# A change to a kernel

A Trainium2 kernel in raw Bass. Each change is traced through the code before it is run; then its result is given, and at the end why.

## The inputs

From the reference program:

~~~python
kernel_name = 'mk_perceiver_d1_seqx_r4_063c63'
~~~

The reference program's inputs, by name, type and shape:

~~~text
x: float32 [4, 256, 256]
ctx_1024: float32 [4, 4096, 256]
mask_BxS2_bf0: bool [4, 4096]
L0_xattn_Wq: float32 [256, 256]
L0_xattn_bq: float32 [256]
L0_xattn_Wkv: float32 [256, 512]
L0_xattn_bkv: float32 [512]
L0_xattn_Wout: float32 [256, 256]
L0_xattn_bout: float32 [256]
L0_attn_Wq: float32 [256, 256]
L0_attn_Wk: float32 [256, 256]
L0_attn_Wv: float32 [256, 256]
L0_attn_Wo: float32 [256, 256]
L0_attn_W_gamma: float32 [16]
L0_attn_b_gamma: float32 [16]
L0_attn_W_lambda: float32 [16]
L0_attn_b_lambda: float32 [16]
L0_ffn_gate_w: float32 [8, 256]
L0_ffn_wg: float32 [8, 128, 256]
L0_ffn_wu: float32 [8, 128, 256]
L0_ffn_wd: float32 [8, 256, 128]
L0_ffn_sg: float32 [128, 256]
L0_ffn_su: float32 [128, 256]
L0_ffn_sd: float32 [256, 128]
~~~

## The kernel

This version passes the check below. Parts that the changes do not touch are left out, as marked.

~~~python
from contextlib import ExitStack
import concourse.bass as bass
import concourse.mybir as mybir
from concourse.bass import ds
F32 = mybir.dt.float32
F32R = mybir.dt.float32r
BF16 = mybir.dt.bfloat16
U8 = mybir.dt.uint8
ALU = mybir.AluOpType
ACT = mybir.ActivationFunctionType
AX = mybir.AxisListType
P = 128
B, T, D = 4, 256, 256
S = 4096
H, HD = 16, 16
NC = D // P
NQ = T // P
NT = B * NQ
CH = 512
NCH = S // CH
KT = S // P
ROWS = 6 * HD
UNITS = 8
TASKS = 16
HPB = 4
LEAD = 22
SCALE = HD ** -0.5
LN_EPS = 1e-5
NORM_EPS2 = 1e-24
E, F = 8, 128
WEIGHTS_LOADED = 12 * 16
KEY_STATS = 10
K_PARTS = (0, 0, 0, 1, 1, 2)
Q_PARTS = (2, 1, 0, 1, 0, 0)
CTXT = 4
LAG = 3
HALF = S // 2
LAST = S - CH
FIRST = list(range(8)) + [16, 17] + list(range(8, 16)) + list(range(18, 22))
EARLY_TASKS = {5: [(), (), (0, 1), (1, 2), (2, 3)], 6: [(3, 4), (4, 5), (5, 6), (6, 7)],
               7: [(7, 8), (), (8, 9), (), (9, 10)], 9: [(), (10, 13), (13, 16)], 10: [(), (16, 18)]}
SECOND, THIRD, SPARE = 10, 16, 18
ROW_LOADS = (1 + 6) * 16
FIRST_LOADS = ROW_LOADS + 6 * 16
LOADS = 12 * 16
SPLIT_PASSES = [(w, t, c) for c in range(NC) for w, t in ((0, 0), (0, 1), (1, 0))]
def build(nc, x, ctx_, mask, Wq, bq, Wkv, bkv, Wout, bout, Aq, Ak, Av, Ao, W_g, b_g, W_l, b_l,
          gate_w, wg, wu, wd, sg, su, sd, out):
    with ExitStack() as top:
        sems = {}
        def sem(name):
            if name not in sems:
                sems[name] = top.enter_context(nc.semaphore(name))
            return sems[name]
        def sb(name, shape, dt=F32, scope=top):
            return scope.enter_context(nc.sbuf_tensor(name, shape, dt))
        ps = top.enter_context(nc.psum_tensor("ps", [P, 8, 512], F32))
        rho_dram = nc.dram_tensor("rho_scratch", [B, H, T], F32)
# ... lines 59 to 73 left out
        wkv = [sb(f"wkv_{n}", [P, NC, 2 * D], F32R, scope=loop) for n in ("high", "low")]
# ... lines 75 to 116 left out
        xn2 = sb("xn2", [P, NT, D], scope=rec)
        xn2T = sb("xn2T", [P, NC, B * T], scope=rec)
        k_sb = sb("k_sb", [P, NT, D], scope=rec)
        kk = sb("kk", [P, NT, D], scope=rec)
        kkb = [sb(f"kkb{i}", [P, NQ, D], scope=rec) for i in range(2)]
        ksq = xn2
        sm = {n: sb("sm_" + n, [P, NT * H], scope=rec)
              for n in ("ss", "ks", "rn", "t", "kbar", "ug", "ul", "eg", "el", "den", "rho", "kscale")}
        rhoT = sb("rhoT", [NT * H, P], scope=rec)
        starts = sb("starts", [P, HPB, T + P], scope=rec)
        rows = [sb(f"rows{i}", [P, H, T + P], scope=rec) for i in range(2)]
        dec = [sb(f"dec{i}", [P, HPB, T + P], scope=rec) for i in range(4)]
        qd = [sb(f"qd{i}", [P, HPB, T], scope=rec) for i in range(4)]
        vT = [sb(f"vT{i}", [P, T], scope=rec) for i in range(2)]
        yT = sb("yT", [P, H // HPB, B * T], scope=rec)
        rec.close()
        moe = ExitStack()
        wraw = [sb(f"wraw{i}", [P, 3, D], scope=moe) for i in range(2)]
        wT = [sb(f"wT{i}", [P, 3, D], scope=moe) for i in range(2)]
        g_raw = sb("g_raw", [E, D], scope=moe)
        gT = sb("gT", [P, NC, E], scope=moe)
        xn3 = sb("xn3", [P, NT, D], scope=moe)
        xn3T = sb("xn3T", [P, NC, B * T], scope=moe)
        lower = sb("lower", [P, E, E], scope=moe)
        lg = sb("lg", [P, NT, E], scope=moe)
        pr = sb("pr", [P, NT, E], scope=moe)
        mx8 = sb("mx8", [P, NT], scope=moe)
        sum8 = sb("sum8", [P, NT], scope=moe)
        ahead = sb("ahead", [P, NT, E, E], scope=moe)
        tie = sb("tie", [P, NT, E, E], scope=moe)
        rank = sb("rank", [P, NT, E], scope=moe)
        cw = sb("cw", [P, E, NT], scope=moe)
        cwe = [sb(f"cwe{i}", [P, NT], scope=moe) for i in range(2)]
        silu = [sb(f"silu{i}", [P, 512], scope=moe) for i in range(2)]
        hT = [sb(f"hT{i}", [P, B * T], scope=moe) for i in range(2)]
        moe.close()
        K_LOADED = 3 * LOADS + LOADS // 2
        def first_bank(n):
            return (4 if n >= SPARE else 6) + n % 2
        def early_range(c, place):
            at = EARLY_TASKS.get(c, [])
            return range(*at[place]) if place < len(at) and at[place] else range(0)
        def context_parts(c):
            return ctxT[c % CTXT], ctxT_low[c % CTXT]
        def context_bank(c):
            return 4 if c == 0 else 0
        def value_bank(c, pair):
            return (0 if c == NCH - 1 else 4) + pair
        block = top.enter_context(nc.Block())
        AHEAD = 27
        NCK = 2 * NCH
        @block.sync
        def _(sp):
            sp.dma_start(x_sb[:, :, :], x.rearrange("b (q p) d -> p (b q) d", p=P)).then_inc(sem("x_loaded"), 16)
            loads = [
# ... lines 172 to 178 left out
                (mask_u8[:, :, :], mask.rearrange("b (c k) -> c b k", k=P)),
            ] + [(gl_bc[:, i, :], w.partition_broadcast(P)) for i, w in enumerate((W_g, b_g, W_l, b_l))]
            for dst, src in loads:
                sp.dma_start(dst, src, allow_slow_non_contiguous=dst.shape[-1] == 2).then_inc(sem("weights_loaded"), 16)
            assert len(loads) * 16 == WEIGHTS_LOADED
            ctx_v = ctx_.rearrange("b (c t p) d -> p (b c) t d", p=P, t=4)
            with sp.Fori(0, B) as b:
                def key_rows(h, lo, hi, done):
                    slot, g, p0 = h % 4, h // 8, HD * (h % 8)
                    for r, part in enumerate(K_PARTS):
                        sp.dma_start(kslot[slot][r * HD:(r + 1) * HD, lo:hi], kp[p0:p0 + HD, g, part, lo:hi]).then_inc(done, 16)
                def query_rows(h, done):
                    slot, g, p0 = h % 4, h // 8, HD * (h % 8)
                    for r, part in enumerate(Q_PARTS):
                        sp.dma_start(qslot[slot][r * HD:(r + 1) * HD, :], qp[p0:p0 + HD, g, part, ds(b * T, T)]).then_inc(done, 16)
                def load_values(h):
                    if h < 2:
                        sp.wait_ge(sem("v_evacuated"), b * NCK + NCK)
                    else:
                        sp.wait_ge(sem("pv_done"), b * (H * UNITS) + (h - 1) * UNITS + 2)
                    sp.dma_start(vslot[h % 2][:, :, :], vall[:, h, :, :]).then_inc(sem(f"v_loaded{h % 2}"), 16)
# ... lines 200 to 249 left out
            def load_expert(i, buf, g3, u3, d3):
                sp.wait_ge(sem("w_transposed"), i + 1)
                done = sem(f"w_loaded{buf}")
                sp.dma_start(wraw[buf][:, 0, :], g3).then_inc(done, 16)
                sp.dma_start(wraw[buf][:, 1, :], u3).then_inc(done, 16)
                sp.dma_start(wraw[buf][:, 2, :].rearrange("p (c f) -> p c f", c=NC),
                             d3.rearrange("(c p) f -> p c f", p=P)).then_inc(done, 16)
# ... lines 257 to 269 left out
        def _(pool):
# ... lines 271 to 280 left out
            def inverse_root(name):
                pool.wait_ge(sem(name + "_var"), 1)
                pool.tensor_tensor(rstd[:, :], veps[:, :], mhalf[:, :], ALU.pow).then_inc(sem(name + "_root"), 1)
# ... lines 284 to 296 left out
            with pool.Fori(0, B) as b:
                for c in range(NCH):
                    cols = slice(c * CH, (c + 1) * CH)
                    for g in range(2):
                        pool.wait_ge(sem("k_mid"), b * NCK + (2 * c + g + 1))
                        if c or g:
                            pool.wait_ge(sem("k_low"), b * NCK + (2 * c + g))
                        pool.tensor_tensor(kp[:, g, 2, cols], r1[g][:, :], kp[:, g, 1, cols], ALU.subtract).then_inc(sem("k_low"), 1)
                def split_max(Hn, par):
                    pool.wait_ge(sem("nm_ready"), Hn + 3)
                    pool.wait_ge(sem("mt_transposed"), Hn + 1)
                    pool.sem_inc(sem("pool_past"), 1)
                    part = sem("mt_parts")
                    pool.tensor_copy(mt[:, par, :, 1], nm[:, par, :]).then_inc(part, 1)
                    pool.wait_ge(part, Hn * 4 + 9)
                    pool.tensor_tensor(nmr[:, :], nm[:, par, :], mt[:, par, :, 1], ALU.subtract).then_inc(part, 1)
                    pool.wait_ge(part, Hn * 4 + 10)
                    pool.sem_inc(sem("pool_past"), 1)
                    pool.tensor_copy(mt[:, par, :, 2], nmr[:, :]).then_inc(part, 1)
                    pool.wait_ge(part, Hn * 4 + 11)
                    pool.tensor_tensor(mt[:, par, :, 3], nmr[:, :], mt[:, par, :, 2], ALU.subtract).then_inc(part, 1)
                with pool.Fori(0, H // 2) as g:
                    for k in range(2):
                        split_max(b * H + (g * 2 + k), k)
            pool.wait_ge(sem("loop_done"), 1)
            pool.memset(starts[:, :, :], 0.0).then_inc(sem("starts0"), 1)
            pool.wait_ge(sem("starts0"), 1)
            for part, w in ((starts[:, :, 0:T], T), (starts[:, :, T:T + P], P)):
                pool.affine_select(out=part, in_=part, compare_op=ALU.not_equal, fill=1.0, base=0,
                                   pattern=[[0, HPB], [-1, w]], channel_multiplier=1).then_inc(sem("starts_ready"), 1)
            inverse_root("ln2")
            inverse_root("ln3")
            pool.wait_ge(sem("x2_ready"), 4)
            pool.memset(lower[:, :, :], 1.0).then_inc(sem("lower0"), 1)
            pool.wait_ge(sem("lower0"), 1)
            pool.affine_select(out=lower[:, :, :], in_=lower[:, :, :], compare_op=ALU.is_gt, fill=0.0, base=0,
                               pattern=[[1, E], [-1, E]], channel_multiplier=0).then_inc(sem("lower_ready"), 1)
        @block.tensor
        def _(pe):
            def transpose(dst, src, idt, **k):
                return pe.matmul(dst, src, idt, start=True, stop=True, is_transpose=True, **k)
            def transpose_all(name, src):
                if name == "on":
                    pe.wait_ge(sem("on_ready"), B)
                for c in range(NC):
                    for half in range(2):
                        for i in range(4):
                            t = half * 4 + i
                            if name != "on":
                                pe.wait_ge(sem(name + "_normed"), t + 1)
                            m = transpose(ps[:, 2 * c + half, i * P:(i + 1) * P], src[:, t, c * P:(c + 1) * P], ident[:, :])
                        m.then_inc(sem(name + "_turned"), 1)
            pe.sem_inc(sem("ctx_transposed"), 2)
            pe.sem_inc(sem("affinity"), 4)
            pe.sem_inc(sem("mixed"), 4)
            pe.sem_inc(sem("pv_done"), 2)
            pe.sem_inc(sem("accT_done"), 1)
            pe.sem_inc(sem("mt_transposed"), 2)
            pe.sem_inc(sem("w_transposed"), 2)
            pe.sem_inc(sem("down_done"), NT)
            pe.wait_ge(sem("ident_ready"), 2)
            transpose_all("ln1", sxn)
            pe.wait_ge(sem("ln1T_ready"), 4)
            pe.wait_ge(sem("weights_loaded"), WEIGHTS_LOADED)
            for g in range(2):
                for half in range(2):
                    i = 2 * g + half
                    for c in range(NC):
                        m = pe.matmul(ps[:, 4 + i, :], wq_sb[:, c, g * P:(g + 1) * P],
                                      sxnT[:, c, half * 512:(half + 1) * 512], start=c == 0, stop=c == NC - 1)
                    m.then_inc(sem("q_proj"), 1)
            pe.wait_ge(sem("wkv_low"), 1)
            def turn(b, c):
                pe.wait_ge(sem(f"ctx_loaded{c % 2}"), b * (8 * NCH) + 16 * (c // 2 + 1))
                if c:
                    pe.wait_ge(sem("ctxT_lows"), b * NCH + c)
                else:
                    pe.wait_ge(sem("max_read"), b * (H * TASKS) + 2)
                for dc in range(NC):
                    for t in range(4):
                        m = transpose(ps[:, context_bank(c) + dc, t * P:(t + 1) * P], ctx_raw[c % 2][:, t, dc * P:(dc + 1) * P], ident[:, :])
                m.then_inc(sem("ctx_transposed"), 1)
            def project_keys(b, c, early=None):
                pe.wait_ge(sem("ctxT_lows"), b * NCH + (c + 1))
                for g in range(2):
                    if c:
                        pe.wait_ge(sem("k_rest"), b * NCK + (2 * c - 1 + g))
                    for n, (wi, ti, dc) in enumerate(SPLIT_PASSES):
                        m = pe.matmul(ps[:, 2 + g, :], wkv[wi][:, dc, g * P:(g + 1) * P], context_parts(c)[ti][:, dc, :],
                                      start=n == 0, stop=n == len(SPLIT_PASSES) - 1)
                    m.then_inc(sem("k_proj"), 1)
                    if early:
                        early(c, 3 + g)
# ... lines 390 to 408 left out
                def max_product(H0, n, i, bank):
                    kc, qt = divmod(i % TASKS, NQ)
                    slot = (i // TASKS) % 4
                    pe.wait_ge(sem("max_read"), H0 * TASKS + (n + 1))
                    pe.matmul(ps[:, bank, :], qslot[slot][0:ROWS + 1, qt * P:(qt + 1) * P],
                              kslot[slot][0:ROWS + 1, kc * 512:(kc + 1) * 512], start=True, stop=True
                              ).then_inc(sem("s1_done"), 1)
# ... lines 416 to 428 left out
                def early_tasks(c, place):
                    for n in early_range(c, place):
                        first_tasks(n, n + 1)
# ... lines 432 to 439 left out
                def max_task(H0, i, g0):
                    hh, k = divmod(i, TASKS)
                    slot, turns = hh % 4, hh // 4
                    if k == 0 or i == LEAD:
                        if slot >= 2:
                            pe.wait_ge(sem(f"k_first{slot}"), b * ROW_LOADS + ROW_LOADS)
                        pe.wait_ge(sem(f"k_loaded{slot}"), b * K_LOADED + (g0 * LOADS + LOADS * turns + LOADS // 2))
                    max_product(H0, i, i, 4 + i % 2)
                def turn_max(H0, hh):
                    pe.wait_ge(sem("mt_parts"), H0 * 4 + (4 * hh + 12))
                    pe.wait_ge(sem("o_reduced"), H0 + (hh + 1))
                    bank = ps[96:100, 6 + hh % 2, 0:P].bitcast(BF16)
                    for qt in range(NQ):
                        m = transpose(bank[:, qt * P:(qt + 1) * P], mt[:, hh % 2, qt, :], identb[:, :], tile_position=(0, 96))
                    m.then_inc(sem("mt_transposed"), 1)
# ... lines 455 to 482 left out
                def weigh(H0, g0, s):
                    hh, u = divmod(s, UNITS)
                    pe.wait_ge(sem("exp_done"), H0 * UNITS + (s + 3))
                    if u == 0:
                        pe.wait_ge(sem("o_reduced"), H0 + (hh + 1))
                        pe.wait_ge(sem(f"v_loaded{hh % 2}"), b * (H * 8) + g0 * (HPB * 8) + 16 * (hh // 2 + 1))
                    for j in range(4):
                        m = pe.matmul(ps[32 * j:32 * j + HD + 1, 6 + hh % 2, 0:T], vslot[hh % 2][:, 4 * u + j, :],
                                      pT[s % 2][:, j, :], start=u == 0, stop=u == UNITS - 1, tile_position=(0, 32 * j))
                    m.then_inc(sem("pv_done"), 1)
# ... lines 493 to 513 left out
            def token_products(name, left, right, chunks):
                for t in range(NT):
                    for c in range(chunks):
                        m = pe.matmul(ps[:, 4 + t // 2, (t % 2) * D:(t % 2 + 1) * D], left[:, c, t * P:(t + 1) * P], right[:, c, :],
                                      start=c == 0, stop=c == chunks - 1)
                    if t % 2:
                        m.then_inc(sem(name), 1)
# ... lines 521 to 535 left out
            def project_queries(b, g):
                if not (g == 0 and isinstance(b, int) and b == 0):
                    pe.wait_ge(sem("rec_q_ready"), b * 2 + g)
                for i, w in enumerate((aqT, avT)):
                    for c in range(NC):
                        m = pe.matmul(ps[:, 0, i * T:(i + 1) * T], w[:, c, g * P:(g + 1) * P], xn2T[:, c, ds(b * T, T)],
                                      start=c == 0, stop=c == NC - 1)
                m.then_inc(sem("qv_proj"), 1)
# ... lines 544 to 558 left out
            def affinity_of(b, hg):
                o = 1 + 3 * (hg % 2)
                pe.wait_ge(sem("rec_q_ready"), b * 2 + (hg // 2 + 1))
                pe.wait_ge(sem("weighted"), b * 8 + (2 * hg + 6))
                for a in range(2):
                    pe.matmul(ps[:, o + a, :], vT[hg // 2][:, 0:P], qd[hg][:, 2 * a:2 * a + 2, :], start=True, stop=True)
                pe.matmul(ps[:, o + 2, :], vT[hg // 2][:, P:T], qd[hg][:, :, P:T], start=True, stop=True
                          ).then_inc(sem("affinity"), 1)
            def batch(b, kb, more=True):
                def mix(hg):
# ... lines 569 to 573 left out
                    for h in range(HPB):
                        col = slice((HPB * hg + h) * HD, (HPB * hg + h + 1) * HD)
                        pe.matmul(ps[32 * h:32 * h + HD, 7, 0:T], kkb[kb][:, 0, col], w[:, h, 0:T],
                                  start=True, stop=False, tile_position=(0, 32 * h))
# ... lines 578 to 588 left out
                mix(2)
                if more:
                    project_queries(b + 1, 1)
                    affinity_of(b + 1, 1)
                mix(3)
            affinity_of(0, 0)
            affinity_of(0, 1)
            with pe.Fori(0, B // 2 - 1) as b2:
                batch(b2 * 2, 0)
                batch(b2 * 2 + 1, 1)
            batch(B - 2, 0)
            batch(B - 1, 1, more=False)
            pe.wait_ge(sem("y_ready"), 4 * B + 1)
            pe.wait_ge(sem("weighted"), 8 * B + 8)
            token_products("y_proj", yT, aoT, H // HPB)
            def turn_weights(e, k, nth):
                pe.wait_ge(sem(f"w_loaded{k}"), nth)
                pe.wait_ge(sem("wT_ready"), e * 2 + 2)
                for i in range(2):
                    for c in range(NC):
                        transpose(ps[:, 0, (2 * i + c) * P:(2 * i + c + 1) * P], wraw[k][:, i, c * P:(c + 1) * P], ident[:, :])
                for c in range(NC):
                    m = transpose(ps[:, 1, c * P:(c + 1) * P], wraw[k][:, 2, c * P:(c + 1) * P], ident[:, :])
                m.then_inc(sem("w_transposed"), 1)
            def gate_up(e, k):
                pe.wait_ge(sem("wT_ready"), e * 2 + 3)
                for half in range(2):
                    pe.wait_ge(sem("h_ready"), e * 2 + (half + 1))
                    for i in range(2):
                        for c in range(NC):
                            m = pe.matmul(ps[:, 2 + 2 * half + i, :], wT[k][:, i, c * P:(c + 1) * P],
                                          xn3T[:, c, half * 512:(half + 1) * 512], start=c == 0, stop=c == NC - 1)
                    m.then_inc(sem("gu_done"), 1)
            def down(e, k):
                pe.wait_ge(sem("wT_ready"), e * 2 + 4)
                for t in range(NT):
                    pe.wait_ge(sem("h_ready"), e * 2 + (t // 4 + 3))
                    pe.wait_ge(sem("down_read"), e * NT + (t + 1))
                    pe.matmul(ps[:, 6 + t % 2, 0:D], hT[k][:, t * P:(t + 1) * P], wT[k][:, 2, :],
                              start=True, stop=True).then_inc(sem("down_done"), 1)
            def expert(e, k, turns, more=True):
                gate_up(e + 1, 1 - k)
                if more:
                    turn_weights(e + 2, k, turns * 48 + 96)
                down(e, k)
            turn_weights(0, 0, 48)
            pe.wait_ge(sem("gate_loaded"), 16)
            for c in range(NC):
                m = transpose(ps[:, 2, c * E:(c + 1) * E], g_raw[:, c * P:(c + 1) * P], ident[0:E, 0:E])
            m.then_inc(sem("gate_turned"), 1)
            pe.wait_ge(sem("gate_ready"), 1)
            pe.wait_ge(sem("wT_ready"), 4)
            transpose_all("ln3", xn3)
            pe.wait_ge(sem("ln3T_ready"), 4)
            gate_up(0, 0)
            for t in range(NT):
                for c in range(NC):
                    m = pe.matmul(ps[:, 6, t * E:(t + 1) * E], xn3T[:, c, t * P:(t + 1) * P], gT[:, c, :],
                                  start=c == 0, stop=c == NC - 1)
            m.then_inc(sem("logits"), 1)
            turn_weights(1, 1, 48)
            pe.wait_ge(sem("logits_read"), 1)
            with pe.Fori(0, E // 2 - 1) as e2:
                for k in range(2):
                    expert(e2 * 2 + k, k, e2)
            expert(E - 2, 0, E // 2 - 1)
            expert(E - 1, 1, E // 2 - 1, more=False)
            down(E, 0)
        @block.scalar
        def _(act):
            def copy(dst, src):
                return act.activation(dst, src, ACT.Copy)
            act.sem_inc(sem("exp_done"), 2)
            act.wait_ge(sem("weights_loaded"), WEIGHTS_LOADED)
            copy(wkv[0][:, :, :], wkv_sb[:, :, :]).then_inc(sem("wkv_high"), 1)
            act.sem_inc(sem("wT_ready"), 2)
            for i in range(4):
                act.wait_ge(sem("ln1_turned"), i + 1)
                copy(sxnT[:, i // 2, (i % 2) * 512:(i % 2 + 1) * 512], ps[:, i, :]).then_inc(sem("ln1T_ready"), 1)
            for i in range(4):
                g, half = divmod(i, 2)
                cols = slice(half * 512, (half + 1) * 512)
                act.wait_ge(sem("q_proj"), i + 1)
                act.activation(qp[:, g, 0, cols], ps[:, 4 + i, :], ACT.Identity, bias=bq_col[:, g:g + 1]).then_inc(sem("q_high"), 1)
                act.wait_ge(sem("q_rest"), i + 1)
                copy(qp[:, g, 1, cols], r1[i % 2][:, :]).then_inc(sem("q_mid"), 1)
            def evacuate(b, c):
                act.wait_ge(sem("ctx_transposed"), b * NCH + (c + 3))
                if c >= CTXT:
                    act.wait_ge(sem("v_proj"), b * NCK + 2 * (c - CTXT + 1))
                copy(ctxT[c % CTXT][:, :, :], ps[:, 0:2, :]).then_inc(sem("ctxT_ready"), 1)
            def key_parts(b, c):
                cols = slice(c * CH, (c + 1) * CH)
                for g in range(2):
                    act.wait_ge(sem("k_proj"), b * NCK + (2 * c + g + 1))
                    act.activation(kp[:, g, 0, cols], ps[:, 2 + g, :], ACT.Identity, bias=bk_col[:, g:g + 1]).then_inc(sem("k_high"), 1)
                for g in range(2):
                    act.wait_ge(sem("k_rest"), b * NCK + (2 * c + g + 1))
                    copy(kp[:, g, 1, cols], r1[g][:, :]).then_inc(sem("k_mid"), 1)
            evacuate(0, 1)
            key_parts(0, 0)
            def cross_attention(b, more=True):
                def values(c, pair):
                    act.wait_ge(sem("v_proj"), b * NCK + (2 * c + pair + 1))
                    kt = 4 * c + 2 * pair
                    copy(vall[:, :, kt:kt + 2, 0:HD].rearrange("p h k e -> p k h e"),
                         ps[:, value_bank(c, pair), :].rearrange("p (k h e) -> p k h e", k=2, h=H)).then_inc(sem("v_evacuated"), 1)
# ... lines 696 to 703 left out
                def qrow(H0, hh):
                    act.wait_ge(sem("mt_transposed"), H0 + (hh + 3))
                    copy(qslot[hh % 4][96:100, :], ps[96:100, 6 + hh % 2, 0:P].bitcast(BF16)).then_inc(sem("qrow_ready"), 1)
                def steps(H0, lo, hi, first=False, last=False):
                    for s in range(lo, hi):
# ... lines 709 to 715 left out
                        if u == 0 and not (first and hh == 0):
                            act.wait_ge(sem("pv_done"), H0 * UNITS + (s + 2))
                            act.wait_ge(sem("accT_done"), H0 + hh)
                            copy(accS[:, :], ps[:, 6 + (hh - 1) % 2, 0:T]).then_inc(sem("acc_copied"), 1)
                        if u == 6 and live and not (last and hh == HPB - 1):
                            qrow(H0, hh + 1)
# ... lines 722 to 732 left out
            cross_attention(B - 1, more=False)
            def turned(name, dst):
                for i in range(4):
                    act.wait_ge(sem(name + "_turned"), i + 1)
                    copy(dst[:, i // 2, (i % 2) * 512:(i % 2 + 1) * 512], ps[:, i, :]).then_inc(sem(name + "T_ready"), 1)
            turned("on", onT)
            for i, dst in enumerate((aqT, akT, avT)):
                act.wait_ge(sem("a_turned"), i + 1)
                copy(dst[:, :, :], ps[:, 4 + i, :].rearrange("p (c e) -> p c e", c=NC)).then_inc(sem("a_ready"), 1)
            turned("ln2", xn2T)
            for i in range(4):
                act.wait_ge(sem("rk_proj"), i + 1)
                pair = ps[:, 4 + i, :].rearrange("p (q e) -> p q e", q=2)
                copy(k_sb[:, 2 * i:2 * i + 2, :], pair).then_inc(sem("rk_ready"), 1)
                act.activation(ksq[:, 2 * i:2 * i + 2, :], pair, ACT.Square).then_inc(sem("rk_squared"), 1)
            def place(b, g):
                act.wait_ge(sem("qv_proj"), b * 2 + (g + 1))
                act.wait_ge(sem("affinity"), b * 4 + (2 * g + 2))
                for hg in (2 * g, 2 * g + 1):
                    for h in range(HPB):
                        r = HPB * (hg % 2) + h
                        act.activation(qd[hg][:, h, :], ps[:, 0, 0:T], ACT.Copy, scale=head_row[:, r:r + 1]).then_inc(sem("q_placed"), 1)
                copy(vT[g][:, :], ps[:, 0, T:2 * T]).then_inc(sem("rec_q_ready"), 1)
            def key_batch(b, kb):
                act.wait_ge(sem("mixed"), b * 4 + 1)
                copy(kkb[kb][:, :, :], kk[:, ds(b * NQ, NQ), :]).then_inc(sem("kkb_ready"), 1)
            def mixed(b, hg):
                act.wait_ge(sem("mixed"), b * 4 + (hg + 5))
                copy(yT[:, hg, ds(b * T, T)], ps[:, 7, 0:T]).then_inc(sem("y_ready"), 1)
            def batch(b, kb, more=True):
                mixed(b, 0)
                if more:
                    place(b + 1, 0)
                mixed(b, 1)
                mixed(b, 2)
                if more:
                    place(b + 1, 1)
                    key_batch(b + 1, 1 - kb)
                mixed(b, 3)
# ... lines 772 to 777 left out
            act.activation(sm["el"][:, :], sm["ul"][:, :], ACT.Exp).then_inc(sem("gate_exp"), 1)
            act.wait_ge(sem("rho_turned"), 1)
            copy(rhoT[:, :], ps[:, 3, 0:P]).then_inc(sem("rhoT_ready"), 1)
            place(0, 1)
            act.wait_ge(sem("ao_turned"), 1)
            copy(aoT[:, :, :], ps[:, 1:3, :].rearrange("p b (c e) -> p (b c) e", c=2)).then_inc(sem("aoT_ready"), 1)
            act.sem_inc(sem("y_ready"), 1)
            act.wait_ge(sem("kk_ready"), 1)
            key_batch(0, 0)
            with act.Fori(0, B // 2 - 1) as b2:
                batch(b2 * 2, 0)
                batch(b2 * 2 + 1, 1)
            batch(B - 2, 0)
            batch(B - 1, 1, more=False)
            def weights(e, k, reused=True):
                act.wait_ge(sem("w_transposed"), e + 3)
                if reused:
                    act.wait_ge(sem("gu_done"), e * 2 - 2)
                copy(wT[k][:, 0:2, :], ps[:, 0, :].rearrange("p (i f) -> p i f", i=2)).then_inc(sem("wT_ready"), 1)
                if reused:
                    act.wait_ge(sem("down_done"), e * NT)
                copy(wT[k][:, 2, :], ps[:, 1, 0:D]).then_inc(sem("wT_ready"), 1)
            def gates(e):
                for half in range(2):
                    act.wait_ge(sem("gu_done"), e * 2 + (half + 1))
                    act.wait_ge(sem("h_ready"), e * 2 + (half + 1))
                    act.activation(silu[half][:, :], ps[:, 2 + 2 * half, :], ACT.Silu).then_inc(sem("silu_done"), 1)
            weights(0, 0, reused=False)
            act.wait_ge(sem("gate_turned"), 1)
            copy(gT[:, :, :], ps[:, 2, 0:NC * E].rearrange("p (c e) -> p c e", c=NC)).then_inc(sem("gate_ready"), 1)
            turned("ln3", xn3T)
            gates(0)
            weights(1, 1, reused=False)
            act.wait_ge(sem("lg_shifted"), 1)
            act.activation(pr[:, :, :], lg[:, :, :], ACT.Exp).then_inc(sem("lg_exp"), 1)
            with act.Fori(0, E // 2 - 1) as e2:
                for k in range(2):
                    gates(e2 * 2 + (k + 1))
                    weights(e2 * 2 + (k + 2), k)
            gates(E - 1)
            weights(E, 0)
            gates(E)
        @block.vector
        def _(dve):
            def statistics(name, src, tiles):
                for t in tiles:
                    dve.bn_stats(stats[:, t, :], src[:, t, :]).then_inc(sem(name + "_stats"), 1)
            def normalise(name, n, src, dst, base):
                dve.wait_ge(sem(name + "_stats"), base * n + n)
                dve.sem_inc(sem("dve_past"), 1)
                for t in range(n):
                    dve.bn_aggr(mv[:, t, :], stats[:, t, :]).then_inc(sem(name + "_aggr"), 1)
                dve.wait_ge(sem(name + "_aggr"), base * n + n)
                dve.tensor_scalar(veps[:, 0:n], mv[:, 0:n, 1], LN_EPS, None, ALU.add).then_inc(sem(name + "_var"), 1)
                refine(name, rstd[:, 0:n], veps[:, 0:n], newt[:, 0:n], base)
                for t in range(n):
                    dve.tensor_scalar(dst[:, t, :], src[:, t, :], mv[:, t, 0:1], rstd[:, t:t + 1], ALU.subtract,
                                      ALU.mult).then_inc(sem(name + "_normed"), 1)
            def refine(name, y, v, tmp, base):
                step = sem(name + "_newton")
                dve.wait_ge(sem(name + "_root"), base + 1)
                dve.tensor_tensor(tmp, y, y, ALU.mult).then_inc(step, 1)
                dve.wait_ge(step, base * 4 + 1)
                dve.tensor_tensor(tmp, tmp, v, ALU.mult).then_inc(step, 1)
                dve.wait_ge(step, base * 4 + 2)
                dve.tensor_scalar(tmp, tmp, -0.5, 1.5, ALU.mult, ALU.add).then_inc(step, 1)
                dve.wait_ge(step, base * 4 + 3)
                dve.tensor_tensor(y, y, tmp, ALU.mult).then_inc(step, 1)
                dve.wait_ge(step, base * 4 + 4)
            dve.sem_inc(sem("max_read"), 2)
            dve.sem_inc(sem("nm_ready"), 2)
            dve.sem_inc(sem("o_reduced"), 2)
            dve.sem_inc(sem("h_ready"), 2)
# ... lines 851 to 856 left out
            dve.wait_ge(sem("wkv_high"), 1)
            dve.tensor_tensor(wkv[1][:, :, :], wkv_sb[:, :, :], wkv[0][:, :, :], ALU.subtract).then_inc(sem("wkv_low"), 1)
            dve.wait_ge(sem("ln1_normed"), NT)
            dve.tensor_tensor(x_sb[:, :, :], x_sb[:, :, :], bout_bc[:, :].unsqueeze(1).broadcast_to([P, NT, D]),
                              ALU.add).then_inc(sem("xb_ready"), 1)
            dve.tensor_scalar(mrow[:, :, :], mask_u8[:, :, :], -3e38, 10.0, ALU.mult, ALU.mult).then_inc(sem("mask_ready"), 1)
            for i in range(4):
# ... lines 864 to 866 left out
                dve.scalar_tensor_tensor(out=r1[i % 2][:, :], in0=ps[:, 4 + i, :], scalar=bq_col[:, g:g + 1],
                                         in1=qp[:, g, 0, cols], op0=ALU.add, op1=ALU.subtract).then_inc(sem("q_rest"), 1)
                dve.wait_ge(sem("q_mid"), i + 1)
                dve.wait_ge(sem("q_rest"), i + 1)
                dve.tensor_tensor(qp[:, g, 2, cols], r1[i % 2][:, :], qp[:, g, 1, cols], ALU.subtract).then_inc(sem("q_low"), 1)
            dve.wait_ge(sem("q_rest"), 4)
            dve.wait_ge(sem("q_low"), 4)
            dve.memset(ps[:, 6:8, :], 0.0).then_inc(sem("acc_zero"), 1)
            def context_low(b, c):
                high, low = context_parts(c)
                turned = ps[:, context_bank(c):context_bank(c) + 2, :]
                if c == 0:
                    dve.wait_ge(sem("ctx_transposed"), b * NCH + 3)
                    dve.tensor_copy(high[:, :, :], turned).then_inc(sem("ctxT_ready"), 1)
                dve.wait_ge(sem("ctxT_ready"), b * NCH + (c + 1))
                dve.tensor_tensor(low[:, :, :], turned, high[:, :, :], ALU.subtract).then_inc(sem("ctxT_lows"), 1)
            def key_rest(b, c, g):
                cols = slice(c * CH, (c + 1) * CH)
                dve.wait_ge(sem("k_high"), b * NCK + (2 * c + g + 1))
                if c:
                    dve.wait_ge(sem("k_low"), b * NCK + (2 * c - 1 + g))
                dve.scalar_tensor_tensor(out=r1[g][:, :], in0=ps[:, 2 + g, :], scalar=bk_col[:, g:g + 1],
                                         in1=kp[:, g, 0, cols], op0=ALU.add, op1=ALU.subtract).then_inc(sem("k_rest"), 1)
            def first_chunk(b):
                context_low(b, 1)
                key_rest(b, 0, 0)
                key_rest(b, 0, 1)
            context_low(0, 0)
            first_chunk(0)
            def cross_attention(b, more=True):
                def max_read(H0, n, i, bank):
                    hh, k = divmod(i, TASKS)
                    kc, qt = divmod(k, NQ)
                    par = hh % 2
                    if k == 0:
                        dve.wait_ge(sem("nm_ready"), H0 + (hh + 1))
                    dve.wait_ge(sem("s1_done"), H0 * TASKS + (n + 1))
                    dve.tensor_reduce(pm[:, par, qt, kc:kc + 1], ps[:, bank, :], AX.X, ALU.max).then_inc(sem("max_read"), 1)
                    if k == TASKS - 1:
                        dve.wait_ge(sem("max_read"), H0 * TASKS + (n + 3))
                        dve.wait_ge(sem("mt_parts"), H0 * 4 + (hh * 4 + 4))
                        dve.tensor_reduce(nm[:, par, :], pm[:, par, :, :], AX.X, ALU.max, negate=True).then_inc(sem("nm_ready"), 1)
                def first_tasks(lo, hi):
                    for n in range(lo, hi):
                        max_read(b * H, n, FIRST[n], first_bank(n))
                def early_tasks(c, place):
                    for n in early_range(c, place):
                        first_tasks(n, n + 1)
# ... lines 915 to 927 left out
                def steps(H0, g0, lo, hi, first=False, last=False):
                    for s in range(lo, hi):
                        hh, u = divmod(s, UNITS)
                        for i in (LEAD + 2 * s, LEAD + 2 * s + 1):
                            if not (last and i >= HPB * TASKS):
                                max_read(H0, i, i, 4 + i % 2)
                        if u == 3 and not (first and hh == 0):
                            dve.wait_ge(sem("accT_done"), H0 + (hh + 1))
                            dst = o_un[:, ds(g0 * (NQ * (HD + 1)) + (hh - 1) * NQ * (HD + 1), NQ * (HD + 1))]
                            dve.tensor_reduce(dst.rearrange("p (q c) -> p q c", q=NQ),
                                              ps[:, 6 + (hh - 1) % 2, T:2 * T].rearrange("p (q j c) -> p q c j", q=NQ, j=4)[:, :, 0:HD + 1, :],
                                              AX.X, ALU.add).then_inc(sem("o_reduced"), 1)
                Hb = b * H
                first_tasks(SPARE, LEAD)
# ... lines 942 to 956 left out
                mean = on[:, ds(b * NQ, NQ), :]
                dve.tensor_tensor(mean, mean, bv_bc[:, :].unsqueeze(1).broadcast_to([P, NQ, D]), ALU.add).then_inc(sem("on_ready"), 1)
            with dve.Fori(0, B - 1) as b:
                cross_attention(b)
# ... lines 961 to 970 left out
            for i in range(4):
                dve.wait_ge(sem("x_proj"), i + 1)
                dve.tensor_tensor(pairs(x_sb, i), bank2(4 + i), pairs(x_sb, i), ALU.add).then_inc(sem("x1_ready"), 1)
                dve.wait_ge(sem("x1_ready"), i + 1)
                statistics("ln2", x_sb, (2 * i, 2 * i + 1))
            normalise("ln2", NT, x_sb, xn2, 0)
            n = [0]
            def chain(name, ins):
                n[0] += 1
                ins.then_inc(sem(name), 1)
                dve.wait_ge(sem(name), n[0])
# ... lines 982 to 985 left out
            for i in range(4):
                cols = slice(2 * H * i, 2 * H * (i + 1))
                dve.wait_ge(sem("rk_ready"), i + 1)
                dve.tensor_reduce(sm["ks"][:, cols], heads(k_sb[:, 2 * i:2 * i + 2, :]), AX.X, ALU.add).then_inc(sem("k_sums"), 1)
                dve.wait_ge(sem("rk_squared"), i + 1)
                dve.tensor_reduce(sm["ss"][:, cols], heads(ksq[:, 2 * i:2 * i + 2, :]), AX.X, ALU.add).then_inc(sem("k_sums"), 1)
            dve.wait_ge(sem("k_sums"), 8)
            dve.tensor_scalar(sm["ss"][:, :], sm["ss"][:, :], NORM_EPS2, None, ALU.max).then_inc(sem("kn_var"), 1)
            dve.wait_ge(sem("kn_sqrt"), 1)
            dve.reciprocal(sm["rn"][:, :], sm["t"][:, :]).then_inc(sem("kn_root"), 1)
# ... lines 996 to 999 left out
            step(dve.tensor_tensor(hv(sm["ul"]), hv(sm["kbar"]), bc(2), ALU.mult))
            dve.tensor_tensor(hv(sm["ug"]), hv(sm["ug"]), bc(1), ALU.add).then_inc(sem("gates"), 1)
            dve.tensor_tensor(hv(sm["ul"]), hv(sm["ul"]), bc(3), ALU.add).then_inc(sem("gates"), 1)
            dve.wait_ge(sem("gate_exp"), 2)
            step(dve.tensor_scalar(sm["den"][:, :], sm["eg"][:, :], 1.0, None, ALU.add))
# ... lines 1005 to 1007 left out
            dve.wait_ge(sem("rho_ready"), 1)
            step(dve.tensor_scalar(sm["t"][:, :], sm["rho"][:, :], -1.0, 1.0, ALU.mult, ALU.add))
            step(dve.tensor_tensor(sm["kscale"][:, :], sm["t"][:, :], sm["rn"][:, :], ALU.mult))
            dve.tensor_tensor(heads(kk[:, :, :]), heads(k_sb[:, :, :]), sm["kscale"][:, :].unsqueeze(2).broadcast_to([P, NT * H, HD]),
# ... lines 1012 to 1014 left out
            def scan(b, kb, turns, hg):
                dve.wait_ge(sem(f"rows_loaded{hg}_{kb}"), turns * 32 + 32)
                dve.wait_ge(sem("mixed"), b * 4 + (hg + 1))
                row = rows[kb][:, 4 * hg:4 * hg + 4, :]
                dve.memset(row[:, :, 0:T + 1:T], 0.0).then_inc(sem("rows_cut"), 1)
                dve.wait_ge(sem("rows_cut"), b * 4 + (hg + 1))
                dve.tensor_tensor_scan(flat(dec[hg][:, :, :]), flat(row), flat(starts[:, :, :]), 0.0,
                                       ALU.mult, ALU.add).then_inc(sem("scan_done"), 1)
            def weight(b, hg):
                o = 1 + 3 * (hg % 2)
                dve.wait_ge(sem("affinity"), b * 4 + (hg + 5))
                dve.wait_ge(sem("scan_done"), b * 4 + (hg + 1))
                w1, w2 = dec[hg][:, :, 0:T], dec[hg][:, :, T:T + P]
                dve.tensor_tensor(w1, w1, ps[:, o:o + 2, :].rearrange("p a (h t) -> p (a h) t", h=2), ALU.mult).then_inc(sem("weighted"), 1)
                dve.tensor_tensor(w2, w2, ps[:, o + 2, :].rearrange("p (h t) -> p h t", h=4), ALU.mult).then_inc(sem("weighted"), 1)
            def batch(b, kb, turns, more=True):
                for hg in range(4):
                    weight(b, hg)
                    if hg < 3:
                        scan(b, kb, turns, hg + 1)
                    elif more:
                        scan(b + 1, 1 - kb, turns + kb, 0)
            dve.memset(ps[:, 7, :], 0.0).then_inc(sem("mix_zero"), 1)
            scan(0, 0, 0, 0)
            with dve.Fori(0, B // 2 - 1) as b2:
                batch(b2 * 2, 0, b2)
                batch(b2 * 2 + 1, 1, b2)
            batch(B - 2, 0, B // 2 - 1)
            batch(B - 1, 1, B // 2 - 1, more=False)
            for i in range(4):
                dve.wait_ge(sem("y_proj"), i + 1)
                dve.tensor_tensor(pairs(x_sb, i), bank2(4 + i), pairs(x_sb, i), ALU.add).then_inc(sem("x2_ready"), 1)
                dve.wait_ge(sem("x2_ready"), i + 1)
                statistics("ln3", x_sb, (2 * i, 2 * i + 1))
            normalise("ln3", NT, x_sb, xn3, 0)
            def values_of(e, k, first=False):
                for half in range(2):
                    dve.wait_ge(sem("silu_done"), e * 2 + (half + 1))
                    if not first:
                        dve.wait_ge(sem("down_done"), e * NT)
                    dve.tensor_tensor(hT[k][:, half * 512:(half + 1) * 512], silu[half][:, :], ps[:, 3 + 2 * half, :],
                                      ALU.mult).then_inc(sem("h_ready"), 1)
            values_of(0, 0, first=True)
            n[0] = 0
            dve.wait_ge(sem("logits"), 1)
            dve.tensor_copy(lg[:, :, :], ps[:, 6, 0:NT * E].rearrange("p (t e) -> p t e", e=E)).then_inc(sem("logits_read"), 1)
            dve.wait_ge(sem("logits_read"), 1)
            over_e = lambda t: t[:, :].unsqueeze(2).broadcast_to([P, NT, E])
            chain("route", dve.tensor_reduce(mx8[:, :], lg[:, :, :], AX.X, ALU.max))
            dve.tensor_tensor(lg[:, :, :], lg[:, :, :], over_e(mx8), ALU.subtract).then_inc(sem("lg_shifted"), 1)
            dve.wait_ge(sem("lg_exp"), 1)
            chain("route", dve.tensor_reduce(sum8[:, :], pr[:, :, :], AX.X, ALU.add))
            chain("route", dve.reciprocal(sum8[:, :], sum8[:, :]))
            chain("route", dve.tensor_tensor(pr[:, :, :], pr[:, :, :], over_e(sum8), ALU.mult))
# ... lines 1069 to 1076 left out
            chain("route", dve.tensor_tensor(flat2(tie), flat2(tie), lower[:, :, :].rearrange("p e f -> p (e f)").unsqueeze(1).broadcast_to([P, NT, E * E]), ALU.mult))
            chain("route", dve.tensor_tensor(flat2(ahead), flat2(ahead), flat2(tie), ALU.add))
            chain("route", dve.tensor_reduce(rank[:, :, :], ahead[:, :, :, :], AX.X, ALU.add))
            chain("route", dve.scalar_tensor_tensor(out=cw[:, :, :].rearrange("p e t -> p t e"), in0=rank[:, :, :], scalar=1.5,
                                           in1=pr[:, :, :], op0=ALU.is_lt, op1=ALU.mult))
            def add(e, k, shared=False):
                if not shared:
                    dve.wait_ge(sem("down_read"), e * NT + 2)
                    dve.tensor_copy(cwe[k][:, :], cw[:, ds(e, 1), :].rearrange("p o t -> p (o t)")).then_inc(sem("cwe_ready"), 1)
                for t in range(NT):
                    dve.wait_ge(sem("down_done"), e * NT + (NT + t + 1))
                    if not shared:
                        if t == 0:
                            dve.wait_ge(sem("cwe_ready"), e + 1)
                        dve.scalar_tensor_tensor(out=x_sb[:, t, :], in0=ps[:, 6 + t % 2, 0:D], scalar=cwe[k][:, t:t + 1],
                                                 in1=x_sb[:, t, :], op0=ALU.mult, op1=ALU.add).then_inc(sem("down_read"), 1)
                    else:
                        dve.tensor_tensor(x_sb[:, t, :], x_sb[:, t, :], ps[:, 6 + t % 2, 0:D], ALU.add).then_inc(sem("down_read"), 1)
            with dve.Fori(0, E // 2 - 1) as e2:
                for k in range(2):
                    values_of(e2 * 2 + (k + 1), 1 - k)
                    add(e2 * 2 + k, k)
            for e in (E - 2, E - 1):
                values_of(e + 1, 1 - e % 2)
                add(e, e % 2)
            add(E, 0, shared=True)
_INS = ['x', 'ctx_1024', 'mask_BxS2_bf0', 'L0_xattn_Wq', 'L0_xattn_bq', 'L0_xattn_Wkv', 'L0_xattn_bkv', 'L0_xattn_Wout',
        'L0_xattn_bout', 'L0_attn_Wq', 'L0_attn_Wk', 'L0_attn_Wv', 'L0_attn_Wo', 'L0_attn_W_gamma', 'L0_attn_b_gamma',
        'L0_attn_W_lambda', 'L0_attn_b_lambda', 'L0_ffn_gate_w', 'L0_ffn_wg', 'L0_ffn_wu', 'L0_ffn_wd', 'L0_ffn_sg',
        'L0_ffn_su', 'L0_ffn_sd']
def kernel(**inputs):
    import numpy as np
    import concourse.bacc as bacc
    from concourse.bass_utils import run_bass_kernel_spmd
    nc = bacc.Bacc("TRN2", target_bir_lowering=False, num_devices=1)
    arrays, args = {}, []
    for name in _INS:
        a = np.ascontiguousarray(inputs[name])
        arrays[f"in_{name}_dram"] = a
        args.append(nc.dram_tensor(f"in_{name}_dram", a.shape, mybir.dt.from_np(a.dtype), kind="ExternalInput").ap())
    o = nc.dram_tensor("out_0_dram", (B, T, D), F32, kind="ExternalOutput").ap()
    build(nc, *args, o)
    r = run_bass_kernel_spmd(nc, [arrays], core_ids=[0])
    return r.results[0]["out_0_dram"]
~~~

## The check

Each version is built for the chip and then run in the instruction-level simulator with its race detector on. The run must end, and the outputs must be finite and agree with the reference within bounds. A version can fail by a data race, a semaphore race, a deadlock, NaN or inf, wrong values, a read of memory that it has not written, or a refusal by the build. The simulator fills memory that was never written with NaN and refuses most reads of bytes that still belong to an earlier tile. The race detector takes semaphore waits and drains, with what follows from them, as order. Queue order serves between TensorE's matmuls and transposes, except in the row-tile case below; on another engine it does not order a compute instruction's write after an earlier compute instruction's read, whatever the distance. It also counts as data races, when nothing orders them, two engines on one PSUM bank and 32-partition quadrant, reads included; two matmuls from different row tiles of one tiling mode into one bank and quadrant; and two Pool instructions in which different Q7 cores both read or both write the same 16 partitions, the cores being counted from each operand's start partition. A wait on an engine's compute instruction covers its earlier compute instructions. Most reads of SBUF or PSUM bytes last written under another tensor's name are refused, padding included.

## Change 1, to the kernel above

~~~diff
--- before.py
+++ after.py
@@ -132,11 +132,13 @@
         rec.close()
         moe = ExitStack()
         wraw = [sb(f"wraw{i}", [P, 3, D], scope=moe) for i in range(2)]
-        wT = [sb(f"wT{i}", [P, 3, D], scope=moe) for i in range(2)]
+        wT = [[sb(f"wT{i}_{n}", [P, 2, D], F32R, scope=moe) for n in ("high", "low")] for i in range(2)]
+        wdT = [sb(f"wdT{i}", [P, D], scope=moe) for i in range(2)]
         g_raw = sb("g_raw", [E, D], scope=moe)
         gT = sb("gT", [P, NC, E], scope=moe)
         xn3 = sb("xn3", [P, NT, D], scope=moe)
         xn3T = sb("xn3T", [P, NC, B * T], scope=moe)
+        xn3T_parts = [sb(f"xn3T_{n}", [P, NC, B * T], F32R, scope=moe) for n in ("high", "low")]
         lower = sb("lower", [P, E, E], scope=moe)
         lg = sb("lg", [P, NT, E], scope=moe)
         pr = sb("pr", [P, NT, E], scope=moe)
@@ -354,6 +356,7 @@
             pe.sem_inc(sem("mt_transposed"), 2)
             pe.sem_inc(sem("w_transposed"), 2)
             pe.sem_inc(sem("down_done"), NT)
+            pe.sem_inc(sem("wT_lows"), 1)
             pe.wait_ge(sem("ident_ready"), 2)
             transpose_all("ln1", sxn)
             pe.wait_ge(sem("ln1T_ready"), 4)
@@ -604,6 +607,7 @@
             def turn_weights(e, k, nth):
                 pe.wait_ge(sem(f"w_loaded{k}"), nth)
                 pe.wait_ge(sem("wT_ready"), e * 2 + 2)
+                pe.wait_ge(sem("wT_lows"), e + 1)
                 for i in range(2):
                     for c in range(NC):
                         transpose(ps[:, 0, (2 * i + c) * P:(2 * i + c + 1) * P], wraw[k][:, i, c * P:(c + 1) * P], ident[:, :])
@@ -611,20 +615,21 @@
                     m = transpose(ps[:, 1, c * P:(c + 1) * P], wraw[k][:, 2, c * P:(c + 1) * P], ident[:, :])
                 m.then_inc(sem("w_transposed"), 1)
             def gate_up(e, k):
-                pe.wait_ge(sem("wT_ready"), e * 2 + 3)
+                pe.wait_ge(sem("wT_lows"), e + 2)
                 for half in range(2):
                     pe.wait_ge(sem("h_ready"), e * 2 + (half + 1))
                     for i in range(2):
-                        for c in range(NC):
-                            m = pe.matmul(ps[:, 2 + 2 * half + i, :], wT[k][:, i, c * P:(c + 1) * P],
-                                          xn3T[:, c, half * 512:(half + 1) * 512], start=c == 0, stop=c == NC - 1)
+                        for n, (wi, ti, c) in enumerate(SPLIT_PASSES):
+                            m = pe.matmul(ps[:, 2 + 2 * half + i, :], wT[k][wi][:, i, c * P:(c + 1) * P],
+                                          xn3T_parts[ti][:, c, half * 512:(half + 1) * 512],
+                                          start=n == 0, stop=n == len(SPLIT_PASSES) - 1)
                     m.then_inc(sem("gu_done"), 1)
             def down(e, k):
                 pe.wait_ge(sem("wT_ready"), e * 2 + 4)
                 for t in range(NT):
                     pe.wait_ge(sem("h_ready"), e * 2 + (t // 4 + 3))
                     pe.wait_ge(sem("down_read"), e * NT + (t + 1))
-                    pe.matmul(ps[:, 6 + t % 2, 0:D], hT[k][:, t * P:(t + 1) * P], wT[k][:, 2, :],
+                    pe.matmul(ps[:, 6 + t % 2, 0:D], hT[k][:, t * P:(t + 1) * P], wdT[k][:, :],
                               start=True, stop=True).then_inc(sem("down_done"), 1)
             def expert(e, k, turns, more=True):
                 gate_up(e + 1, 1 - k)
@@ -638,8 +643,10 @@
             m.then_inc(sem("gate_turned"), 1)
             pe.wait_ge(sem("gate_ready"), 1)
             pe.wait_ge(sem("wT_ready"), 4)
+            pe.wait_ge(sem("wT_lows"), 2)
             transpose_all("ln3", xn3)
-            pe.wait_ge(sem("ln3T_ready"), 4)
+            pe.wait_ge(sem("ln3T_ready"), 8)
+            pe.wait_ge(sem("ln3T_lows"), 4)
             gate_up(0, 0)
             for t in range(NT):
                 for c in range(NC):
@@ -793,10 +800,10 @@
                 act.wait_ge(sem("w_transposed"), e + 3)
                 if reused:
                     act.wait_ge(sem("gu_done"), e * 2 - 2)
-                copy(wT[k][:, 0:2, :], ps[:, 0, :].rearrange("p (i f) -> p i f", i=2)).then_inc(sem("wT_ready"), 1)
+                copy(wT[k][0][:, :, :], ps[:, 0, :].rearrange("p (i f) -> p i f", i=2)).then_inc(sem("wT_ready"), 1)
                 if reused:
                     act.wait_ge(sem("down_done"), e * NT)
-                copy(wT[k][:, 2, :], ps[:, 1, 0:D]).then_inc(sem("wT_ready"), 1)
+                copy(wdT[k][:, :], ps[:, 1, 0:D]).then_inc(sem("wT_ready"), 1)
             def gates(e):
                 for half in range(2):
                     act.wait_ge(sem("gu_done"), e * 2 + (half + 1))
@@ -805,7 +812,9 @@
             weights(0, 0, reused=False)
             act.wait_ge(sem("gate_turned"), 1)
             copy(gT[:, :, :], ps[:, 2, 0:NC * E].rearrange("p (c e) -> p c e", c=NC)).then_inc(sem("gate_ready"), 1)
-            turned("ln3", xn3T)
+            turned("ln3", xn3T_parts[0])
+            for i in range(4):
+                copy(xn3T[:, i // 2, (i % 2) * 512:(i % 2 + 1) * 512], ps[:, i, :]).then_inc(sem("ln3T_ready"), 1)
             gates(0)
             weights(1, 1, reused=False)
             act.wait_ge(sem("lg_shifted"), 1)
@@ -1046,7 +1055,16 @@
                 dve.tensor_tensor(pairs(x_sb, i), bank2(4 + i), pairs(x_sb, i), ALU.add).then_inc(sem("x2_ready"), 1)
                 dve.wait_ge(sem("x2_ready"), i + 1)
                 statistics("ln3", x_sb, (2 * i, 2 * i + 1))
+            def weights_low(e, k):
+                dve.wait_ge(sem("wT_ready"), e * 2 + 3)
+                dve.tensor_tensor(wT[k][1][:, :, :], ps[:, 0, :].rearrange("p (i f) -> p i f", i=2), wT[k][0][:, :, :],
+                                  ALU.subtract).then_inc(sem("wT_lows"), 1)
+            weights_low(0, 0)
             normalise("ln3", NT, x_sb, xn3, 0)
+            for i in range(4):
+                part = (slice(None), i // 2, slice((i % 2) * 512, (i % 2 + 1) * 512))
+                dve.wait_ge(sem("ln3T_ready"), i + 1)
+                dve.tensor_tensor(xn3T_parts[1][part], ps[:, i, :], xn3T_parts[0][part], ALU.subtract).then_inc(sem("ln3T_lows"), 1)
             def values_of(e, k, first=False):
                 for half in range(2):
                     dve.wait_ge(sem("silu_done"), e * 2 + (half + 1))
@@ -1092,12 +1110,16 @@
                                                  in1=x_sb[:, t, :], op0=ALU.mult, op1=ALU.add).then_inc(sem("down_read"), 1)
                     else:
                         dve.tensor_tensor(x_sb[:, t, :], x_sb[:, t, :], ps[:, 6 + t % 2, 0:D], ALU.add).then_inc(sem("down_read"), 1)
+            weights_low(1, 1)
             with dve.Fori(0, E // 2 - 1) as e2:
                 for k in range(2):
                     values_of(e2 * 2 + (k + 1), 1 - k)
+                    weights_low(e2 * 2 + (k + 2), k)
                     add(e2 * 2 + k, k)
             for e in (E - 2, E - 1):
                 values_of(e + 1, 1 - e % 2)
+                if e == E - 2:
+                    weights_low(E, 0)
                 add(e, e % 2)
             add(E, 0, shared=True)
 _INS = ['x', 'ctx_1024', 'mask_BxS2_bf0', 'L0_xattn_Wq', 'L0_xattn_bq', 'L0_xattn_Wkv', 'L0_xattn_bkv', 'L0_xattn_Wout',
~~~

### Trace

1. The hunks in order.
   - Allocation: `wT[i]` becomes a high/low F32R pair of [P, 2, D]. `wdT[i]`, [P, D], is new, and so is the pair `xn3T_parts`.
   - PE preset: `pe.sem_inc(sem("wT_lows"), 1)`.
   - `turn_weights` gains a wait on `wT_lows`.
   - `gate_up` waits on `wT_lows` and makes six passes per output bank. `down` reads `wdT`.
   - Before and after `transpose_all("ln3")`: new waits `wT_lows` 2, `ln3T_ready` 8, `ln3T_lows` 4.
   - ACT `weights` writes `wT[k][0]` and `wdT[k]`.
   - ACT `turned("ln3", xn3T_parts[0])` is followed by four more copies of PSUM banks 0..3 into `xn3T`.
   - DVE: `weights_low` reads bank 0, and four subtractions read banks 0..3 for the low part. There are further `weights_low` calls before and inside the expert loop.

2. Space. `wT` was 2 × 3072 = 6144 bytes per partition. It is now 4 × 2048 + 2 × 1024 = 10240. The parts add 2 × 8192 = 16384. Growth is 20 KiB in the `moe` scope, which sums to about 66 KiB. The `rec` scope starts where `moe` does, and its two `rows` buffers alone take 2 × 16 × 384 × 4 = 49152 bytes, with four 8 KiB tensors and more beside them, so the peak is not set by `moe`.
   The shift moves `g_raw` to offset 16384. Its load is in left-out lines. Nothing printed turns this into a fault.

3. Does the preset on `wT_lows` mix two incrementing engines? PE adds 1, DVE adds the rest. The first DVE increment follows `dve.wait_ge(sem("wT_ready"), 3)`. That needs ACT's `weights(0, 0)`, which waits `w_transposed` 3, posted by PE's `turn_weights(0)`. The PE preset precedes that on PE's own stream. So value 1 is always PE's and values 2, 3, ... are always DVE's. Closed by the wait `e * 2 + 3`.

4. First trip of weights. `turn_weights(0)` waits `wT_lows` 1 and fills banks 0 and 1. ACT copies bank 0 (`wT_ready` 3), then bank 1 (4). DVE `weights_low(0, 0)` reads bank 0 after 3, while ACT is on bank 1 or later bank 2. ACT's next bank 0 read is in `turned("ln3")`, after `ln3_turned` 1. PE posts that only after `wT_lows` 2. Bank 0 is ordered here.
   DVE then runs `normalise`, which PE's transposes need. PE's wait for `wT_lows` 2 needs only the step before `normalise`, so no cycle arises.

5. The ln3 evacuation, by hand. PE transposes into banks 0, 1, 2, 3 with `ln3_turned` 1..4. ACT runs `copy(dst..., ps[:, i, :])` into the high part, giving `ln3T_ready` 1..4. DVE, for i = 0, waits `ln3T_ready` 1 and reads `ps[:, 0, :]`; for i = 3 it waits 4 and reads bank 3. The first ACT read of each bank is thus before DVE's.
   The second ACT series is `for i in range(4): copy(xn3T[...], ps[:, i, :])`. Which wait holds ACT back from bank 0 until DVE's subtraction on bank 0 is done? Between the two series ACT has no wait at all. `ln3T_lows` is waited on only by PE.

6. Does the order hold the other way, with DVE after the second ACT copy? The second series posts `ln3T_ready` 5..8, while DVE waits only `i + 1`, at most 4. So DVE's read of bank i follows ACT's first copy but has no relation to ACT's second. For i = 3 both become runnable nearly together: DVE reads bank 3 after value 4, ACT reads it after three more copies. Bank 2 is the same, and so are 0 and 1.
   All these accesses span all four quadrants. The Trainium skill's PSUM page says ScalarE read with VectorE read on one bank and quadrant raises `PSUM_COLLISION`, reads included. The check counts it as a data race too. Is there some later common wait that would order them? PE's `ln3T_ready` 8 and `ln3T_lows` 4 only join the two streams afterwards, so the suspicion stands as a fault.

7. Does anything fail earlier or stop the run? Values: `xn3T_parts[0]` is written by ACT in F32R form and its low part by DVE as F32R, so the F32R matmuls read rounded producers. `SPLIT_PASSES` gives (weight, input, chunk) and the indices `wT[k][wi][:, i, ...]` and `xn3T_parts[ti][:, c, ...]` match the shapes. Each DVE subtraction has one PSUM input and one SBUF input, which is legal.

8. The first trip of the loop, e2 = 0, k = 0. PE: `gate_up(1)` waits `wT_lows` 3, `turn_weights(2)` waits 3 and `wT_ready` 6, then `down(0)`. DVE: `values_of(1)`, then `weights_low(2, 0)` waits `wT_ready` 7, then `add(0)`. ACT's first copy in `weights(2)` waits `gu_done` 2 and yields 7 without needing `down`. Its second copy waits `down_done` 16, after `down(0)`, which needs `add(0)` reads. DVE reaches `add(0)` once 7 arrives, so nothing locks.
   The overwrite of `wT[0][1]` follows `gate_up(0)` through `gu_done` 2.

9. Last trip. `turn_weights(8)` waits `wT_lows` 9, being preset 1 plus `weights_low` 0..7. `weights_low(E, 0)` runs in e = 6 and waits `wT_ready` 19, ACT's first copy for 8. `gate_up(8)` waits 10. `gate_up(7)` waits 9, already given. `down` for e = 8 waits `wT_ready` 20 and reads `wdT[0]`, written after `down_done` 64. Counts agree.

10. Bank 0 reuse by `turn_weights(1)` comes after PE has waited `ln3T_ready` 8 and `ln3T_lows` 4, so both readers are finished. `gate_up(0)` overwrites banks 2 and 3 under the same waits. PE against the readers is sound; only the two readers against each other are not.

11. Weighing. One fault remains: ACT's second copies of banks 0..3 and DVE's low subtractions on the same banks have no order in either direction. It is independent of loop counts and is met once on every run. Deadlock, space and values show nothing sooner. The forecast is a data race reported on PSUM banks 0..3 around `ln3T_ready`.

Verdict before the run: it fails with a data race (chance of passing: 4 in 100).

### Result

The version failed with a data race.

~~~text
PsumBankConflict: PSUM bank conflict (core 0): Activation READ(ps) and the earlier DVE READ(ps) both use PSUM bank 0, partitions 0-31, and nothing orders them: the earlier instruction is DVE instruction #1466 and engine Activation is only synchronized with DVE instructions through #1465.
Prior Instruction I-8686 : DVE TensorTensor wait:S[ln3T_ready]>=1 out=[dt.float32r@xn3T_low_set:[[2048, 128], [1, 512]]] in=[dt.float32@ps_set:[[4096, 128], [1, 512]], dt.float32r@xn3T_high_set:[[2048, 128], [1, 512]]] op=AluOpType.subtract  update:S[ln3T_lows]++1
Current Instruction I-6859 : ACT Activation out=[dt.float32@xn3T_set:[[2048, 128], [1, 512]]] in=[dt.float32@ps_set:[[4096, 128], [1, 512]], 0, 1, 0] func=ActivationFunctionType.Copy  update:S[ln3T_ready]++1
~~~

## Trying a fix

Steps 5 and 6 found this fault. The message's DVE subtraction waits `ln3T_ready` >= 1 and reads bank 0; the Activation copy into `xn3T` knows DVE only through #1465, not #1466. A repair must make ACT wait for each bank's `ln3T_lows` increment.

~~~diff
--- before.py
+++ after.py
@@ -815,4 +815,5 @@
             turned("ln3", xn3T_parts[0])
             for i in range(4):
+                act.wait_ge(sem("ln3T_lows"), i + 1)
                 copy(xn3T[:, i // 2, (i % 2) * 512:(i % 2 + 1) * 512], ps[:, i, :]).then_inc(sem("ln3T_ready"), 1)
             gates(0)
~~~

Each second copy now follows the subtraction on its bank. DVE needs only `ln3T_ready` 1 to 4, all posted by the first series, so no cycle forms. PE still gets 8 and 4. Bank 0 reads by `weights_low` are parted from ACT's next ones through PE's `wT_lows` waits. The remaining risk is a hidden fault from the shifted `moe` addresses against left-out loads, or the error bounds; both look small. Chance of passing: 88 in 100.

The patched version passed the check.

The run shows that the patched version satisfies the check, with the left-out lines in it; it was not run on a chip. The patch cures the fault and keeps the whole change, giving up the overlap of ACT's second copy of a bank with DVE's subtraction on that same bank; on different banks the two may still overlap. "A repair must make ACT wait" is too strong: DVE's subtractions could instead wait `ln3T_ready` at `i + 5`, after the second copies.

## Why change 1 failed

The deciding rule is that two engines on one bank and quadrant need an order, reads included. It stands in the check's text and on the Trainium skill's PSUM page. Before the change ACT was the only printed reader of what the ln3 transposes wrote to banks 0 to 3, and PE's wait for `ln3T_ready` 4 kept the next matmuls behind it.

On a chip, overlapping reads would raise `PSUM_COLLISION` and mostly return wrong data. Whether they would overlap in time is not run, but nothing printed prevents it.

The trace in hindsight. The forecast was right. Step 5 decided it, by asking which wait holds ACT's second read of bank 0 and finding none, and step 6 closed the other direction; both hold. Recounted: 10240 and 16384 bytes, about 66 KiB for `moe`, `wT_lows` 9 and 10, `wT_ready` 19 and 20, `down_done` 64. Step 2's remark on the load of `g_raw` leans on left-out lines. The patched version keeps the same buffers and counts, so its pass settles the doubt of step 2 and bears out steps 8 and 9, for the simulator only.

To carry over. When a change adds an access to a PSUM bank and quadrant that another engine also reads or writes, look for waits, direct or through other engines, that order the two accesses in one direction. A later engine that waits for both does not order them against each other.
